# A change to a kernel

A Trainium2 kernel in raw Bass. Each change is traced through the code before it is run; then its result is given, and at the end why.

## The inputs

From the reference program:

~~~python
kernel_name = 'mk_flamingo_gated_d4_seqx_r8_f17b95'
~~~

The reference program's inputs, by name, type and shape:

~~~text
x: float32 [16, 64, 128]
ctx_1024: float32 [16, 64, 128]
mask_BxS_ff1: float32 [16, 64]
mask_BxS2_ik0: int32 [16, 64]
g_xattn: float32 [4]
g_ffn: float32 [4]
L0_ffn_gate_w: float32 [8, 128]
L0_ffn_gate_b: float32 [8]
L0_ffn_w1: float32 [8, 128, 512]
L0_ffn_b1: float32 [8, 512]
L0_ffn_w2: float32 [8, 512, 128]
L0_ffn_b2: float32 [8, 128]
L1_xattn_wq: float32 [128, 128]
L1_xattn_bq: float32 [128]
L1_xattn_wk: float32 [128, 128]
L1_xattn_bk: float32 [128]
L1_xattn_wv: float32 [128, 128]
L1_xattn_bv: float32 [128]
L1_xattn_wo: float32 [128, 128]
L1_xattn_bo: float32 [128]
L1_ffn_Wg: float32 [8, 128]
L1_ffn_W1: float32 [8, 352, 128]
L1_ffn_W2: float32 [8, 128, 352]
L1_ffn_W3: float32 [8, 352, 128]
L2_xattn_Ws: float32 [128, 128]
L2_xattn_W: float32 [128, 128]
L2_xattn_w: float32 [128, 1]
L2_xattn_b: float32 [1, 128]
L2_xattn_Wcw: float32 [1, 128]
L2_xattn_bcw: float32 [1]
L2_xattn_Wcb: float32 [1, 128]
L2_xattn_bcb: float32 [1]
L2_ffn_Wg: float32 [16, 128]
L2_ffn_W1: float32 [16, 128, 128]
L2_ffn_b1: float32 [16, 128]
L2_ffn_W2: float32 [16, 128, 128]
L2_ffn_b2: float32 [16, 128]
L2_ffn_W3: float32 [16, 128, 128]
L2_ffn_b3: float32 [16, 128]
L3_xattn_W_q: float32 [128, 128]
L3_xattn_W_k: float32 [128, 128]
L3_xattn_W_v: float32 [128, 128]
L3_xattn_W_o: float32 [128, 128]
L3_ffn_shared_up: float32 [1, 128, 512]
L3_ffn_shared_down: float32 [1, 512, 128]
L3_ffn_routed_up: float32 [8, 128, 512]
L3_ffn_routed_down: float32 [8, 512, 128]
L3_ffn_router_w: float32 [128, 8]
~~~

## The kernel

This version passes the check below. Parts that the changes do not touch are left out, as marked.

~~~python
import itertools
from contextlib import ExitStack
import numpy as np
import concourse.bass as bass
from concourse import mybir
F32 = mybir.dt.float32
F32R = mybir.dt.float32r
BF16 = mybir.dt.bfloat16
I32 = mybir.dt.int32
ACT = mybir.ActivationFunctionType
ALU = mybir.AluOpType
AX = mybir.AxisListType.X
P = 128
B, S = 16, 64
T = B * S
TILES = T // P
HALF = T // 2
HT = TILES // 2
HEADS, HD = 16, 8
PAIRS = B // 2
EPS = 1e-5
DECAY = 0.9
NEG = -1e30
class Moe:
    def __init__(self, layer, experts, hidden, gated, slots, topk, ahead, orders, routed=None):
# ... lines 26 to 29 left out
        self.up = hidden * (2 if gated else 1)
# ... lines 31 to 43 left out
    def index(self, e, t=None):
        return [i for i, s in enumerate(self.steps) if s[0] == e and (t is None or s[2] in (None, t))]
# ... lines 46 to 58 left out
    def who(self, step, quarters, t=None):
# ... lines 60 to 75 left out
def flamingo(nc, a, out):
    ctx = ExitStack()
    with ctx:
        def sb(name, shape, dt=F32):
            return ctx.enter_context(nc.sbuf_tensor(name, shape, dt))
        def sem(name):
            return ctx.enter_context(nc.semaphore(name))
        x = sb("x", [P, T])
        n = sb("n", [P, T])
        n_hi = sb("n_hi", [P, T], F32R)
        n_lo = sb("n_lo", [P, T], F32R)
        xc = sb("xc", [P, T])
        sq = sb("sq", [P, T])
# ... lines 89 to 104 left out
        g_sb = sb("g_sb", [P, 2, T])
        y_g = sb("y_g", [P, 2, T])
# ... lines 107 to 117 left out
        ident, cen_w, tg = packed["ident"], packed["cen"], packed["gates"]
# ... lines 119 to 125 left out
        ones_w = sb("ones_w", [P, P])
        starts = {e: sb(f"starts{e}", [P, TILES * e]) for e in (8, 16)}
        minus_half = sb("minus_half", [P, TILES])
        qmask = sb("qmask", [P, S], I32)
# ... lines 130 to 135 stand in the diff
        g_rows = [nc.dram_tensor(f"g_rows{m.layer}", (m.routed, T), F32, kind="Internal").ap() for m in MOES]
        mx = sb("mx", [P, 2, HEADS])
        rsum = sb("rsum", [P, 2, HEADS])
        ao = sb("ao", [P, 2, P])
        st2 = sb("st2", [P, 2, 8])
        ps = ctx.enter_context(nc.psum_tensor("ps", [P, 8, 512], F32))
        kexp = work[:, 0:4 * T].rearrange("p (b h k) -> p b h k", b=B, h=4)
        q_rows = work[:, 4 * T:6 * T].rearrange("p (r t) -> p r t", r=2)
        s_sub = work[:, 8 * T:10 * T].rearrange("p (r c) -> p r c", r=2)
        p_exp, p_tr = y_g, g_sb
        k_raw = g_sb
        qT, aoT = xc, sq
        SCB = (2, 0)
        DOTS = (6, 5)
# ... lines 150 to 152 left out
        KBANK = ({(t, r): 6 + r for t in range(2) for r in range(2)}, {(0, 0): 4, (0, 1): 4, (1, 0): 6, (1, 1): 6})
        VBANK = ((6, 7, 7, 7), (0, 1, 0, 1))
        ROWBANK = ((0, 1), (5, 7))
        QBANK, OBANK = (0, 6), (3, 7)
# ... lines 157 to 162 stand in the diff
        table = sb("table", [P, 1])
        h_part = [h_act[:, i // 2, (i % 2) * HALF:(i % 2 + 1) * HALF] for i in range(4)]
        h_part += [y_g[:, i // 2, (i % 2) * HALF:(i % 2 + 1) * HALF] for i in range(4)]
        values1 = vblk[0][:].rearrange("p b h c -> p (b h c)")
        h_part += [tile[:, i * HALF:(i + 1) * HALF] for tile, count in ((txt, 2), (kT[0], 2), (values1, 4)) for i in range(count)]
# ... lines 168 to 179 left out
            return cols(w_f32[:, 8 * P:16 * P] if e < 8 else diag, e, P)
        in_x, in_ctx = sem("in_x"), sem("in_ctx")
        in_pack = {name: sem(f"in_{name}") for name in (*PACKS, "mask")}
        consts = sem("consts")
# ... lines 184 to 190 stand in the diff
        once = {k: sem(f"rt_{k}") for k in ("logit", "cur", "e", "w", "gtr", "gT", "rows")}
        mo = [{k: sem(f"m{m.layer}_{k}") for k in ["hid", "act", "h_used", "whu", "wlu"] + ["mul"] * m.gated
              + ["wlu_first"] + (["scaled", "sel"] if m.layer == 2 else ["hi", "lo", "whd", "wld", "wld_first", "gate", "acc"]) + ["xn"] * (m.layer == 3)} for m in MOES]
        w_in = [[sem(f"w{m.layer}_in{u}") for u in range(m.slots if m.layer != 2 else 0)] for m in MOES]
        w2_up_in, w2_down_in = [sem(f"w2_up_in{u}") for u in range(4)], [sem(f"w2_down_in{u}") for u in range(2)]
        g_in = [sem(f"g_in{e}") for e in range(8)]
        s_out = sem("s_out")
        def route_view(name, width):
            return rt[name][:, 0:TILES * width].rearrange("p (c e) -> p c e", e=width)
        def linker(eng, s):
            count = [0]
            def link(ins):
                count[0] += 1
                ins.then_inc(s, 1)
                eng.wait_ge(s, count[0])
            return link
        def half(t):
            return slice(t * HALF, (t + 1) * HALF)
# ... lines 209 to 232 left out
            return range(2) if t is None else [t]
        POOL_SUMS = [g for g in range(2, 2 * B) if g % 2 == 0]
        def sum_of(g, features, part=slice(0, 32)):
            b, f = g // 2, (g // 2) % (B // 2) * S + 32 * (g % 2)
# ... lines 237 to 242 stand in the diff
        @block.sync
        def _(sp):
            sp.dma_start(x[:, :], a["xT"]).then_inc(in_x, 16)
            sp.dma_start(packed["p_first"][:, :], a["p_first"]).then_inc(in_pack["p_first"], 16)
# ... lines 247 to 262 left out
            def spread2(t, u):
# ... lines 264 to 267 left out
                rows = g_rows[2][es, half(t)]
                sp.dma_start(g_half[:, es], rows.unsqueeze(0).broadcast_to([P, *rows.shape])).then_inc(g_in[u], 16)
            def spread(m, e):
                sp.dma_start(g_all[:, e % 8], g_rows[m.layer][e:e + 1, :].broadcast_to([P, T])).then_inc(g_in[e % 8], 16)
            for m in MOES:
# ... lines 273 to 277 left out
                if m.layer == 2:
# ... lines 279 to 290 left out
                    sp.wait_ge(x2["bc"], 4)
# ... lines 292 to 294 left out
                    for t in range(2):
                        sp.wait_ge(once["gT"], nth(m, t))
                        sp.dma_start(g_rows[2][:, half(t)], gT[0:16, half(t)]).then_inc(once["rows"], 16)
                        sp.wait_ge(once["rows"], 16 * nth(m, t))
# ... lines 299 to 301 left out
                for e in range(m.slots):
                    if m.layer == 3 and e == 1:
                        sp.wait_ge(mo[2]["h_used"], MOES[2].index(7, 1)[0] + 1)
# ... lines 305 to 311 left out
                sp.dma_start(g_rows[m.layer], gT[0:m.routed, :]).then_inc(once["rows"], 16)
                sp.wait_ge(once["rows"], 16 * nth(m))
# ... lines 314 to 317 left out
            for t in range(2):
                sp.wait_ge(x_done[t], 8)
# ... lines 320 to 322 left out
        def _(pe):
            def keep_busy(count, bank):
                for _ in range(count):
                    pe.matmul(ps[:, bank], warm[:, 0:P], warm[:, :], start=True, stop=True)
            def norm_mean(j, t):
                if j:
# ... lines 329 to 335 stand in the diff
                mm.then_inc(ln["var"], 1)
# ... lines 337 to 347 stand in the diff
                for c in range(t * HT, (t + 1) * HT):
                    mm = pe.matmul(ps[:, bank, c * E:(c + 1) * E], n[:, c * P:(c + 1) * P], wg[m.layer], start=True, stop=True)
# ... lines 350 to 363 stand in the diff
                if t == 1 and i == 0:
                    pe.wait_ge(pre["kcp"], r + 1)
                if i == 1:
# ... lines 367 to 371 left out
            def prepare_values(i, q):
# ... lines 373 to 381 left out
                for b in range(4 * q, 4 * q + 4):
                    for h2 in range(2):
                        mm = pe.matmul(ps[h2 * S:(h2 + 1) * S, VBANK[i][q], (b % 4) * P:(b % 4 + 1) * P],
                                       ctxT[:, b * S:(b + 1) * S], w[:, 4], start=True, stop=True)
                mm.then_inc(pre["v"], 1)
# ... lines 387 to 390 left out
            def prepare_weighted():
                pe.wait_ge(x2["fb"], 1)
                for t in range(2):
                    mm = pe.matmul(ps[0:2, t], l2uvpad, ctxT[:, half(t)], start=True, stop=True)
                mm.then_inc(pre["uv"], 1)
            def queries(i, t):
# ... lines 397 to 399 left out
                pe.wait_ge(ln["n"], 2 * (2, 6)[i] + t + 1)
                pe.matmul(ps[:, QBANK[t]], w[:, 0], n[:, half(t)], start=True, stop=True)
                pe.matmul(ps[:, QBANK[t] + 1], w[:, 1], n[:, half(t)], start=True, stop=True).then_inc(at["q"], 1)
            def scores(i, p):
                g = PAIRS * i + p
                pe.wait_ge(at["q_rows_lo"], 2 * i + p // HT + 1)
                pe.wait_ge(at["q_rows_hi"], 2 * i + p // HT + 1)
# ... lines 407 to 409 left out
                for low in range(2):
                    cols = slice(256 * low, 256 * low + 256)
                    for top in range(2):
                        rows = slice(64 * top, 64 * top + 64)
                        for b in range(2):
                            c = p * P + b * S
                            mm = pe.matmul(ps[b * S:(b + 1) * S, SCB[p % 2] + top, cols], q_rows[rows, low, c:c + S],
                                           kexp[rows, 2 * p + b], start=True, stop=True)
                mm.then_inc(at["sc"], 1)
            def attention(i):
                w = (wqk1, wqk3)[i]
                base = PAIRS * i
                def turn(p):
                    g = base + p
                    pe.wait_ge(at["exp"], g + 1)
                    for hp in range(8):
                        if hp % 4 == 0 and g:
                            pe.wait_ge(at["trcp"], 2 * g - 1 + hp // 4)
                        mm = pe.transpose(ps[:, 4 + hp // 4, (hp % 4) * P:(hp % 4 + 1) * P],
                                          p_exp[:, p % 2, hp * P:(hp + 1) * P], ident)
                        if hp % 4 == 3:
                            mm.then_inc(at["tr"], 1)
                def values(p):
# ... lines 433 to 437 left out
                    for hp in range(8):
                        if hp % 4 == 0:
                            pe.wait_ge(at["trcp"], 2 * g + 1 + hp // 4)
                        for b in range(2):
                            mm = pe.matmul(ps[b * S:(b + 1) * S, 6, hp * 18:(hp + 1) * 18],
                                           p_tr[:, p % 2, hp * P + b * S:hp * P + (b + 1) * S],
                                           vblk[i][:, 2 * p + b, hp], start=True, stop=True)
                    mm.then_inc(at["pv"], 1)
                def turn_out(p):
# ... lines 447 to 450 left out
                    pe.transpose(ps[:, 7, 0:P], ao[:, p % 2], ident).then_inc(at["aot"], 1)
                def project(t):
                    pe.wait_ge(at["aocp"], base + HT * (t + 1))
# ... lines 454 to 503 left out
            def pair_sums():
                for g in range(2 * B):
# ... lines 506 to 540 left out
                    for q in range(4):
                        mm = pe.matmul(ps[32 * q:32 * q + 32, DOTS[g // B]], l2pad[:, 31 - g:63 - g],
                                       pairs[:, g % 6, q * 512:(q + 1) * 512], start=False, stop=(g % B == B - 1))
                    mm.then_inc(x2["dot"], 1)
            def moe(m, after={}):
                s, L = mo[m.layer], m.layer
                E = m.routed
# ... lines 548 to 550 left out
                def products(dst, e, lo, size, rows, hi, low, first=True, last=True):
                    passes = [(w_hi, hi), (w_hi, low), (w_lo, hi)]
                    for c, (wt, mv) in enumerate(passes):
                        for i in range(len(dst)):
                            mm = pe.matmul(dst[i], wap(wt, e, lo, size, rows), mv[i],
                                           start=(first and c == 0), stop=(last and c == 2))
                    return mm
                def up(step):
                    e, k, t = m.steps[step]
                    if step == m.index(e)[0]:
                        low_ready(pe, m, e, "u")
                    if L == 2 and step == 16:
                        pe.wait_ge(ln["lo"], 2 * L + 2)
                    if not m.gated:
                        if m.freed(step):
                            pe.wait_ge(s["act"], m.freed(step))
                        f, size = m.chunks[k]
                        q = quarter(m, step)
                        mm = products([ps[0:size, q + i] for i in range(len(halves_of(t)))], e, f, size, P,
                                      [n_hi[:, half(i)] for i in halves_of(t)], [n_lo[:, half(i)] for i in halves_of(t)])
                        mm.then_inc(s["hid"], 1)
                        return
                    sl = step % 2
                    if step >= 2:
                        pe.wait_ge(s["mul"], step - 1)
                    if L == 2:
                        for i in range(2):
                            hi, lo = (w[:, i * P:(i + 1) * P] for w in (up2_hi(e), up2_lo(e)))
                            dst = ps[:, 2 * sl + i]
                            pe.matmul(dst, hi, n_hi[:, half(t)], start=True, stop=False)
                            pe.matmul(dst, hi, n_lo[:, half(t)], start=False, stop=False)
                            mm = pe.matmul(dst, lo, n_hi[:, half(t)], start=False, stop=True)
                        mm.then_inc(s["hid"], 1)
                        return
                    f, size = m.chunks[k]
                    for i in range(2):
                        mm = products([ps[0:size, 2 * sl + i]], e, i * m.hidden + f, size, P, [n_hi[:, half(t)]], [n_lo[:, half(t)]])
                    mm.then_inc(s["hid"], 1)
                def down(step):
# ... lines 590 to 597 left out
                    pe.wait_ge(s["lo"], step + 1)
# ... lines 599 to 612 left out
                    products([ps[:, acc + i] for i in halves_of(t)], e, m.up + k * P, P, size, hv[0], hv[1], **ends).then_inc(s["h_used"], 1)
                def turn_gates(ts=(0, 1)):
                    pe.wait_ge(once["w"], nth(m, ts[0]))
                    w = route_view("w", E)
                    for t in ts:
                        for c in range(HT):
                            mm = pe.transpose(ps[0:E, 6 + t, c * P:(c + 1) * P], w[:, t * HT + c], ident)
                    mm.then_inc(once["gtr"], 1)
# ... lines 621 to 623 left out
                def spread_gate(step):
# ... lines 625 to 629 left out
                    pe.matmul(ps[:, 6 + step % 2], ident[0:E, e:e + 1].broadcast_to([E, P]), gT[0:E, half(t)], start=True, stop=True).then_inc(s["sel"], 1)
                if L == 2:
                    for g in pair_sums():
                        if g == 29:
                            pe.wait_ge(ln["lo"], 2 * L + 1)
                            up(0)
                        if g == 30:
                            pe.wait_ge(x2["sumA"], own_sums(2 * B - 1))
                            up(1)
                    turn_gates((0,))
                    keep_busy(14, 4)
                    up(2)
                    out_bias(0)
                    up(3)
                    weights_out(1, 0)
                    weights_out(1, 1)
                    up(4)
                    norm_mean(5, 1)
                    up(5)
                    norm_var(5, 1)
                    up(6)
                    up(7)
                    norm_spread(5, 1)
                    up(8)
                    up(9)
                    logits(m, 1)
                    up(10)
                    spread_gate(0)
                    up(11)
                    spread_gate(1)
                    for step in range(12, m.ahead):
                        up(step)
# ... lines 662 to 671 stand in the diff
                    up(0)
# ... lines 673 to 681 stand in the diff
                for step in range(m.total):
                    for later in range(m.ahead_of(step - 1), m.ahead_of(step)):
                        up(later)
                    down(step)
# ... lines 686 to 705 left out
            for t in range(2):
                norm_mean(0, t)
            for t in range(2):
                norm_var(0, t)
            for t in range(2):
                norm_spread(0, t)
            pe.wait_ge(in_ctx, 16)
            pe.wait_ge(in_pack["p_attn1"], 16)
            prepare_values(0, 0)
            prepare_values(0, 1)
            pe.wait_ge(ln["xc"], 2)
            norm_mean(1, 0)
# ... lines 718 to 732 stand in the diff
            def first_features():
                pe.wait_ge(mo[1]["mul"], MOES[1].total)
                features(0)
            moe(MOES[1], {42: [lambda: norm_mean(4, 0)], 43: [lambda: norm_var(4, 0)], 44: [lambda: norm_spread(4, 0)], 46: [first_features]})
            moe(MOES[2], {19: [lambda: norm_mean(6, 0)], 21: [lambda: norm_var(6, 0)], 24: [lambda: norm_spread(6, 0)], 28: [lambda: queries(1, 0)]})
            attention(1)
            norm_rest(7)
            moe(MOES[3])
# ... lines 741 to 757 stand in the diff
            def load_table(function):
                act.activation(table[:, :], minus_half[:, 0:1], function)
            def copy_values(i, q):
# ... lines 761 to 763 left out
                for h2 in range(2):
                    rows = slice(64 * h2, 64 * h2 + 64)
                    src = ps[rows, VBANK[i][q]].rearrange("p (b h c d) -> p (b h) c d", b=4, h=8, c=2)[:, :, h2]
                    dst = vblk[i][rows, 4 * q:4 * q + 4].rearrange("p b h (c d) -> p (b h) c d", c=2)[:, :, h2, 0:8]
                    ins = act.copy(dst, src)
                ins.then_inc(pre["vcp"], 1)
            def copy_keys(i, t, r):
# ... lines 771 to 774 left out
                else:
                    act.copy(dst, src).then_inc(pre["kcp"], 1)
            def split_hi_up(m, e):
                s, u = mo[m.layer], e % m.slots
                if m.layer == 2:
                    act.wait_ge(w2_up_in[e // 4], 16)
                    act.copy(up2_hi(e), up2_f32(e)).then_inc(s["whu"], 1)
# ... lines 782 to 786 left out
                act.copy(w_hi[:, o:o + m.up], w_f32[:, o:o + m.up]).then_inc(s["whu"], 1)
            def split_hi_down(m, e):
# ... lines 789 to 792 left out
                act.copy(w_hi[:, o + m.up:o + m.width], w_f32[:, o + m.up:o + m.width]).then_inc(s["whd"], 1)
# ... lines 794 to 805 left out
            def expand_keys(i, t, h):
# ... lines 807 to 810 left out
                ins = act.activation(kexp[:, 8 * t:8 * t + 8, h], src, ACT.Copy, scale=hmask[:, h:h + 1])
                if h == 3:
                    ins.then_inc(at["kexp"], 2)
            def attention(i):
                base = PAIRS * i
                def out_copy(p):
                    act.wait_ge(at["aot"], base + p + 1)
                    if i == 0:
                        ins = act.activation(aoT[:, p * P:(p + 1) * P], ps[:, 7, 0:P], ACT.Identity, bias=abias[:, 6:7])
                    else:
                        ins = act.copy(aoT[:, p * P:(p + 1) * P], ps[:, 7, 0:P])
                    ins.then_inc(at["aocp"], 1)
# ... lines 823 to 826 left out
                for p in range(PAIRS):
# ... lines 828 to 835 left out
                    for hh in range(2):
# ... lines 837 to 839 left out
                        act.copy(p_tr[:, p % 2, half(hh)], ps[:, 4 + hh]).then_inc(at["trcp"], 1)
# ... lines 841 to 851 left out
            def weights_tanh(t):
                act.wait_ge(x2["wb"], t + 1)
                for r in range(2):
                    ins = act.activation(stp[:, 2 + r], stp[:, r], ACT.Tanh, bias=l2b[:, 1 + r:2 + r])
                ins.then_inc(x2["tw"], 1)
            def pair_sums():
                def copy_features(t):
                    act.wait_ge(x2["feat"], t + 2)
                    act.copy(xc[:, half(t)], ps[:, FEAT_COPY[t]]).then_inc(x2["fb"], 1)
                def first_tanh():
                    for part in range(2):
                        act.wait_ge(x2["sumA"], part + 1)
                        dst = pairs[:, 0, 1024 * part:1024 * part + 1024]
                        ins = act.activation(dst, dst, ACT.Tanh, bias=l2b[:, 0:1])
                    ins.then_inc(x2["tanh"], 1)
# ... lines 867 to 872 left out
                for g in range(1, 2 * B):
# ... lines 874 to 888 left out
                    if g in POOL_SUMS:
                        act.wait_ge(x2["sumB"], POOL_SUMS.index(g) + 1)
# ... lines 891 to 893 left out
            def first_routing():
                E = MOES[2].routed
# ... lines 896 to 898 left out
            def moe(m, after={}):
                s, L = mo[m.layer], m.layer
                E = m.routed
# ... lines 902 to 909 left out
                def hidden(step):
                    e, k, t = m.steps[step]
                    act.wait_ge(s["hid"], step + 1)
                    if not m.gated:
                        if m.freed(step):
                            act.wait_ge(s["lo"], m.freed(step))
# ... lines 916 to 921 left out
                    if step >= parts:
                        act.wait_ge(s["h_used" if L == 2 else "lo"], step - parts + 1)
# ... lines 924 to 926 left out
                def high(step):
                    if not m.gated:
# ... lines 929 to 931 left out
                        act.copy(places(h_hi, m, step), places(h_act, m, step)).then_inc(s["hi"], 1)
# ... lines 933 to 938 left out
                    act.copy(h_hi[0:size, (step % 4) // 2, half(step % 2)], src).then_inc(s["hi"], 1)
                def copy_gates(t=0):
                    act.wait_ge(once["gtr"], nth(m, t))
                    if L == 2:
                        act.copy(gT[0:E, half(t)], ps[0:E, 6 + t]).then_inc(once["gT"], 1)
                    else:
                        act.copy(gT[0:E, :], ps[0:E, 6:8].rearrange("p a c -> p (a c)")).then_inc(once["gT"], 1)
# ... lines 946 to 950 left out
                if L == 2:
# ... lines 952 to 970 left out
                    norm_high(5, 1)
# ... lines 972 to 990 left out
                    norm_square(6, 0)
                    norm_copy(6, 0)
                    query_rows(1, 0)
# ... lines 994 to 1000 stand in the diff
                    if not m.gated:
# ... lines 1002 to 1007 stand in the diff
                        routing()
                    if step == 8:
                        copy_gates()
# ... lines 1011 to 1020 left out
            for t in range(2):
                norm_square(0, t)
            act.wait_ge(in_ctx, 16)
            for t in range(2):
                act.activation(diag[:, half(t)], ctxT[:, half(t)], ACT.Square).then_inc(pre["kv"], 1)
                norm_copy(0, t)
            split_hi_up(MOES[0], 0)
            copy_values(0, 0)
            copy_values(0, 1)
            norm_square(1, 0)
            norm_copy(1, 0)
# ... lines 1032 to 1039 stand in the diff
            copy_keys(0, 1, 1)
            split_hi_down(MOES[0], 1)
            heads = {step: [lambda h=h: expand_keys(0, 0, h)] for h, step in enumerate((17, 20, 23, 26))}
            moe(MOES[0], {**heads, 41: [lambda: norm_square(2, 0)], 42: [lambda: norm_copy(2, 0)], 43: [lambda: load_table(ACT.Exp)]})
# ... lines 1044 to 1047 left out
            moe(MOES[1], {45: [lambda: norm_square(4, 0)], 46: [lambda: norm_copy(4, 0)], 48: [lambda: load_table(ACT.Exp)]})
            pair_sums()
            moe(MOES[2])
            attention(1)
            norm_rest(7)
            moe(MOES[3])
        @block.vector
# ... lines 1055 to 1068 stand in the diff
                tmp = ps[:, banks + 1].rearrange("p (b s) -> p b s", s=S)
                b0 = abias[:, bias:bias + 1] if bias is not None else 0.0
                b1 = abias[:, bias + 1:bias + 2] if bias is not None else 0.0
                dve.scalar_tensor_tensor(v, ps[:, banks].rearrange("p (b s) -> p b s", s=S), b0, bcast(rope[:, tab], 1, 8), ALU.add, ALU.mult)
                link(dve.scalar_tensor_tensor(tmp, tmp, b1, bcast(rope[:, tab + 1], 1, 8), ALU.add, ALU.mult))
                return dve.tensor_tensor(v, v, tmp, ALU.add)
            def turn_keys(i, t, part):
                dst, by_cos, by_sin = (v[:, half(t)].rearrange("p (b s) -> p b s", s=S) for v in (kT[i], k_raw[:, 0], k_raw[:, 1]))
                if part == 0:
                    dve.wait_ge(pre["kcp"], 4 * i + 2 * t + 2)
                    link(dve.tensor_tensor(dst, by_cos, bcast(rope[:, 2], 1, 8), ALU.mult))
                elif part == 1:
                    link(dve.tensor_tensor(by_sin, by_sin, bcast(rope[:, 3], 1, 8), ALU.mult))
                else:
                    dve.tensor_tensor(dst, dst, by_sin, ALU.add).then_inc(pre["k"], 1)
            def query_rows(i, t):
# ... lines 1085 to 1087 left out
                dve.tensor_scalar(q_rows[:, 0, half(t)], qT[:, half(t)], rmask[:, 0:1], None, ALU.mult).then_inc(at["q_rows_lo"], 1)
            def attention(i):
                base = PAIRS * i
                def soft(p):
# ... lines 1092 to 1098 left out
                    dve.tensor_tensor(s_sub[:, p % 2].rearrange("p (h k) -> p h k", k=S), sc, bcast(mx[:, p % 2], 2, S),
                                      ALU.subtract).then_inc(at["sub"], 1)
                def output(p):
# ... lines 1102 to 1107 left out
                    dve.tensor_tensor(ao[:, p % 2].rearrange("p (h d) -> p h d", d=HD), o[:, :, 0:HD], bcast(rsum[:, p % 2], 2, HD),
                                      ALU.mult).then_inc(at["ao"], 1)
                def update(t):
                    dve.wait_ge(at["proj"], 2 * i + t + 1)
                    bo = abias[:, 5:6] if i == 0 else 0.0
                    dve.scalar_tensor_tensor(x[:, half(t)], ps[:, OBANK[t]], bo, x[:, half(t)], ALU.add, ALU.add).then_inc(x_done[t], 1)
# ... lines 1114 to 1135 left out
            def softmax(t):
                dve.wait_ge(x2["dot"], B * (t + 1))
                link(dve.tensor_reduce(st2[:, 0], dots(t), AX, ALU.max))
                dve.tensor_tensor(dots(t), dots(t), bcast(st2[:, 0], 2, S), ALU.subtract).then_inc(x2["soft"], 1)
# ... lines 1140 to 1143 left out
            def weigh(t):
# ... lines 1145 to 1148 left out
                dve.tensor_tensor(stp[:, 0:2], stp[:, 0:2], bcast(st2[:, 1], 1, 2), ALU.mult).then_inc(x2["wb"], 1)
            def scale_rows(t):
                dve.wait_ge(x2["tw"], t + 1)
                rows = slice(t * P // 2, (t + 1) * P // 2)
                link(dve.tensor_scalar(stp[:, 0:2], stp[:, 2:4], tg[:, 2:3], None, ALU.mult))
                for r in range(2):
                    dve.tensor_tensor((diag, sq)[r][:, half(t)].rearrange("p (c f) -> p c f", f=8), bcast(perm[:, rows], 2, 8),
                                      bcast(stp[:, r], 1, P // 2), ALU.mult).then_inc(x2["d"], 1)
            def update(t):
                dve.wait_ge(x2["bc"], 2 * t + 1)
                link(dve.tensor_tensor(ps[:, ROWBANK[t][0]], n[:, half(t)], ps[:, ROWBANK[t][0]], ALU.mult))
                link(dve.tensor_tensor(x[:, half(t)], x[:, half(t)], ps[:, ROWBANK[t][0]], ALU.add))
                dve.wait_ge(x2["bc"], 2 * t + 2)
                dve.tensor_tensor(x[:, half(t)], x[:, half(t)], ps[:, ROWBANK[t][1]], ALU.add).then_inc(x_done[t], 1)
            def pair_sums():
# ... lines 1164 to 1169 left out
                def copy_value(q):
                    dve.wait_ge(pre["v"], 4 + q + 1)
                    for h2 in range(2):
                        rows = slice(64 * h2, 64 * h2 + 64)
                        src = ps[rows, VBANK[1][q]].rearrange("p (b h c d) -> p (b h) c d", b=4, h=8, c=2)[:, :, h2]
                        dst = vblk[1][rows, 4 * q:4 * q + 4].rearrange("p b h (c d) -> p (b h) c d", c=2)[:, :, h2, 0:8]
                        ins = dve.tensor_copy(dst, src)
                    ins.then_inc(pre["vcp"], 1)
# ... lines 1178 to 1226 left out
            def top(cur, count, width, chosen, between, tiles):
# ... lines 1228 to 1230 left out
                for c in range(c1 - c0):
                    ins = dve.max(top8[:, c], cur[:, c])
# ... lines 1233 to 1262 left out
                    link(dve.tensor_tensor(same, same, bcast(packed["before"], 1, c1 - c0), ALU.mult))
# ... lines 1264 to 1317 left out
            def moe(m, after={}, between={}):
                s, L = mo[m.layer], m.layer
                E = m.routed
# ... lines 1321 to 1328 left out
                def scale(step):
# ... lines 1330 to 1337 left out
                    dve.tensor_tensor(h, h, g_half[:, e], ALU.mult).then_inc(s["scaled"], 1)
                def low(step):
                    dve.wait_ge(s["hi"], step + 1)
                    if m.gated:
                        size = m.chunks[m.steps[step][1]][1]
                        hi, lo = (h[0:size, (step % 4) // 2, half(step % 2)] for h in (h_hi, h_lo))
                        src = h_part[step % parts][0:size]
                    else:
                        hi, lo, src = (places(h, m, step) for h in (h_hi, h_lo, h_act))
                    dve.tensor_tensor(lo, src, hi.bitcast(F32), ALU.subtract).then_inc(s["lo"], 1)
                def gate(e, t=None):
# ... lines 1349 to 1353 left out
                    if L == 0:
                        dve.scalar_tensor_tensor(dst, yy, moe_bias[0][:, e, 4:5], g, ALU.add, ALU.mult).then_inc(s["gate"], 1)
                    else:
                        dve.tensor_tensor(dst, yy, g, ALU.mult).then_inc(s["gate"], 1)
                def accumulate(e):
# ... lines 1359 to 1363 left out
                    dve.tensor_tensor(x[:, :], x[:, :], y_g[:, e % 2], ALU.add).then_inc(s["acc"], 1)
                def differences():
# ... lines 1366 to 1371 left out
                    dve.tensor_tensor(route_view("cur", E), lg, bcast(rt_m[:, 3, 0:TILES], 2, E), ALU.subtract).then_inc(once["cur"], 1)
# ... lines 1373 to 1378 left out
                if L == 2:
# ... lines 1380 to 1382 left out
                    def add(t):
                        dve.wait_ge(s["h_used"], m.last_of(t))
                        dve.tensor_tensor(x[:, half(t)], ps[:, 4 + t], x[:, half(t)], ALU.add).then_inc(x_done[t], 1)
# ... lines 1386 to 1443 left out
                def advance():
                    step = next(steps)
                    if m.gated:
                        if step < m.total:
                            product(step)
                        for more in between.get(step, ()):
                            more()
                        if step >= 2:
                            low(step - 1)
                        next_weights(step, 2, 5)
# ... lines 1454 to 1459 stand in the diff
                    for more in after.get(step, ()):
                        more()
# ... lines 1462 to 1478 stand in the diff
                while advance() + 1 < m.total + m.gated:
                    pass
            dve.memset(var_w[:, :], 1.0 / P)
# ... lines 1482 to 1489 left out
            for t in range(2):
                norm_eps(0, t)
            for t in range(2):
                dve.wait_ge(pre["kv"], t + 1)
                link(dve.tensor_tensor_scan(h_act[:, 1, half(t)], h_act[:, 0, half(t)], diag[:, half(t)], 0.0, ALU.mult, ALU.add))
                norm_out(0, t)
                dve.wait_ge(tg_ready, 1)
                dve.wait_ge(ln["n"], t + 1)
                link(dve.scalar_tensor_tensor(n[:, half(t)], n[:, half(t)], tg[:, 0:1], h_act[:, 1, half(t)], ALU.mult, ALU.mult))
                dve.tensor_tensor(x[:, half(t)], x[:, half(t)], n[:, half(t)], ALU.add).then_inc(x_done[t], 1)
            norm_eps(1, 0)
            def first_output():
                dve.tensor_scalar(wqk1[:, 5], wqk1[:, 5], tg[:, 1:2], None, ALU.mult).then_inc(pre["wo"], 1)
                dve.tensor_scalar(abias[:, 5:6], abias[:, 4:5], tg[:, 1:2], None, ALU.mult)
            def second_output():
                dve.wait_ge(in_pack["p_rest"], 16)
                dve.tensor_scalar(wqk3[:, 5], wqk3[:, 5], tg[:, 3:4], None, ALU.mult).then_inc(pre["wo"], 1)
            def mask_bias():
                dve.wait_ge(in_pack["mask"], 16)
                link(dve.tensor_scalar(mbias[:, 0], qmask[:, :], -1.0, 1.0, ALU.mult, ALU.add))
                dve.tensor_scalar(mbias[:, 1], mbias[:, 0], NEG, None, ALU.mult).then_inc(consts, 1)
# ... lines 1511 to 1523 left out
        def _(pool):
            link = linker(pool, pool_link)
            def norm_power(j, t):
                r = slice(t * HT, (t + 1) * HT)
                pool.wait_ge(ln["eps"], 2 * j + t + 1)
                pool.tensor_tensor(rstd[:, r], var_eps[:, r], minus_half[:, r], ALU.pow).then_inc(ln["rstd"], 1)
            def low_weights(m, e, part):
# ... lines 1531 to 1533 left out
                pool.tensor_tensor(w_lo[:, o + c0:o + c1], w_f32[:, o + c0:o + c1], w_hi[:, o + c0:o + c1].bitcast(F32),
                                   ALU.subtract).then_inc(s[f"wl{part}_first"], 1)
# ... lines 1536 to 1539 left out
            def low_up2(e):
                pool.wait_ge(mo[2]["whu"], e + 1)
                pool.tensor_tensor(up2_lo(e), up2_f32(e), up2_hi(e).bitcast(F32), ALU.subtract).then_inc(mo[2]["wlu_first"], 1)
            def pair_sums():
                for g in POOL_SUMS:
# ... lines 1545 to 1551 left out
                    pool.tensor_tensor(*sum_of(g, xc[:, half(g // B)]), ALU.add).then_inc(x2["sumB"], 1)
            for i in range(2):
                link(pool.memset(vblk[i][:].rearrange("p b h c -> p (b h c)"), 0.0))
                for h2 in range(2):
                    ones = vblk[i][64 * h2:64 * h2 + 64].rearrange("p b h (c d) -> p (b h) c d", c=2)[:, :, h2, 8:9]
                    ins = pool.memset(ones, 1.0)
                    if i + h2 < 2:
                        link(ins)
            ins.then_inc(zeros, 1)
# ... lines 1561 to 1601 left out
    c["before"] = np.tile(np.tril(np.ones((4, 4), np.float32), -1).reshape(1, 16), (P, 1))
# ... lines 1603 to 1609 left out
def kernel(**inputs):
# ... lines 1611 to 1614 left out
    def rows(v):
# ... lines 1616 to 1660 left out
~~~

## The check

Each version is built for the chip and then run in the instruction-level simulator with its race detector on. The run must end, and the outputs must be finite and agree with the reference within bounds. A version can fail by a data race, a semaphore race, a deadlock, NaN or inf, wrong values, a read of memory that it has not written, or a refusal by the build. The simulator fills memory that was never written with NaN and refuses most reads of bytes that still belong to an earlier tile.

## Change 1, to the kernel above

~~~diff
--- before.py
+++ after.py
@@ -130,6 +130,9 @@
         mbias = sb("mbias", [P, 2, S])
         var_eps = sb("var_eps", [P, TILES])
         rstd = sb("rstd", [P, TILES])
+        bn = sb("bn", [P, HT, 6])
+        mv = sb("mv", [P, HT, 2])
+        n_rows = sq[:, HALF:T]
         rt = {k: sb(f"rt_{k}", [P, TILES * 16]) for k in ("lg", "cur", "e", "top8", "above", "equal", "rank", "chosen", "w")}
         rt_m = sb("rt_m", [P, 4, 4 * TILES])
         gT = sb("gT", [16, T])
@@ -157,6 +160,8 @@
         LNBANK = {(j, t): (t, 2 + t, 4 + t) for j in range(8) for t in range(2)}
         LNBANK.update({(j, t): (4 + t, 6 + t, 4 + t) for j in (2, 4) for t in range(2)})
         LNBANK.update({(5, 1): (5, 7, 5), (2, 1): (6, 7, 6), (6, 0): (6, 7, 6), (6, 1): (6, 7, 6)})
+        TURNED = [(j, 1) for j in (1, 3, 7)]
+        SPREAD = [(j, t) for j in range(8) for t in range(2) if (j, t) not in TURNED]
         pairs = work[:, 0:12 * T].rearrange("p (r c) -> p r c", r=6)
         g_all = work[:, 4 * T:12 * T].rearrange("p (e t) -> p e t", e=8)
         g_half = work[:, 4 * T:12 * T].rearrange("p (e t) -> p e t", e=16)
@@ -184,7 +189,7 @@
         tg_ready, zeros = sem("tg_ready"), sem("zeros")
         dve_link, pool_link = sem("dve_link"), sem("pool_link")
         x_done = [sem("x_done0"), sem("x_done1")]
-        ln = {k: sem(f"ln_{k}") for k in ("mean", "xc", "sq", "var", "eps", "rstd", "bc", "n", "hi", "lo")}
+        ln = {k: sem(f"ln_{k}") for k in ("mean", "xc", "sq", "var", "eps", "rstd", "bc", "turn", "rows", "back", "n", "hi", "lo")}
         pre = {k: sem(f"pre_{k}") for k in ("kv", "scan", "proj", "k", "v", "vcp", "kcp", "txt", "txtcp", "uv", "uvcp", "uv_dram", "uv_in", "wo")}
         at = {k: sem(f"at_{k}") for k in ("q", "qT", "q_rows_lo", "q_rows_hi", "kexp", "sc", "max", "sub", "exp", "tr", "trcp", "pv", "ao", "aot", "aocp", "proj")}
         x2 = {k: sem(f"x2_{k}") for k in ("feat", "fb", "sumA", "sumB", "tanh", "dot", "soft", "exp", "wb", "tw", "d", "bc")}
@@ -237,6 +242,8 @@
             count = part.stop - part.start
             return (pairs[:, g % 6].rearrange("p (f s) -> p f s", s=S)[:, part], bcast(features[:, f + part.start:f + part.stop], 2, S),
                     bcast(txt[:, b * S:(b + 1) * S], 1, count))
+        def nth_norm(j, t):
+            return (TURNED if (j, t) in TURNED else SPREAD).index((j, t)) + 1
         def own_sums(g):
             return g + 2 - len([p for p in POOL_SUMS if p <= g])
         block = ctx.enter_context(nc.Block())
@@ -329,7 +336,7 @@
                     pe.wait_ge(x_done[t], j)
                 pe.matmul(ps[:, LNBANK[j, t][0]], cen_w, x[:, half(t)], start=True, stop=True).then_inc(ln["mean"], 1)
             def norm_var(j, t):
-                pe.wait_ge(ln["sq"], 2 * j + t + 1)
+                pe.wait_ge(ln["sq"], nth_norm(j, t))
                 for i in range(HT):
                     c = t * HT + i
                     mm = pe.matmul(ps[:, LNBANK[j, t][1], i:i + 1], sq[:, c * P:(c + 1) * P], var_w[:, :], start=True, stop=True)
@@ -337,11 +344,21 @@
             def norm_spread(j, t):
                 pe.wait_ge(ln["rstd"], 2 * j + t + 1)
                 if LNBANK[j, t][2] == LNBANK[j, t][0]:
-                    pe.wait_ge(ln["xc"], 2 * j + t + 1)
+                    pe.wait_ge(ln["xc"], nth_norm(j, t))
                 for i in range(HT):
                     c = t * HT + i
                     mm = pe.matmul(ps[:, LNBANK[j, t][2], i * P:(i + 1) * P], rstd[:, c:c + 1].broadcast_to([P, P]), ident, start=True, stop=True)
                 mm.then_inc(ln["bc"], 1)
+            def norm_turn(j):
+                pe.wait_ge(x_done[1], j)
+                for i in range(HT):
+                    mm = pe.transpose(ps[:, 5, i * P:(i + 1) * P], x[:, HALF + i * P:HALF + (i + 1) * P], ident)
+                mm.then_inc(ln["turn"], 1)
+            def norm_back(j):
+                pe.wait_ge(ln["rows"], nth_norm(j, 1))
+                for i in range(HT):
+                    mm = pe.transpose(ps[:, 5, i * P:(i + 1) * P], n_rows[:, i * P:(i + 1) * P], ident)
+                mm.then_inc(ln["back"], 1)
             def logits(m, t):
                 E, bank = m.routed, 6 + (t if m.layer == 2 else 0)
                 pe.wait_ge(ln["n"], 2 * (2 * m.layer + 1) + t + 1)
@@ -350,14 +367,12 @@
                 mm.then_inc(once["logit"], 1)
             def norm_rest(j):
                 norm_spread(j, 0)
-                norm_mean(j, 1)
+                norm_turn(j)
                 if j == 3:
                     prepare_text(0, 7)
                 else:
                     keep_busy(2, 7)
                 logits(MOES[j // 2], 0)
-                norm_var(j, 1)
-                pe.wait_ge(ln["xc"], 2 * j + 2)
             def prepare_keys(i, t, r):
                 if i == 0 and t == 0:
                     pe.wait_ge(pre["vcp"], r + 1)
@@ -662,10 +677,10 @@
                 elif L == 1:
                     pe.wait_ge(ln["lo"], 2 * L + 1)
                     up(0)
-                    norm_spread(3, 1)
                     up(1)
+                    norm_back(3)
+                    up(2)
                     logits(m, 1)
-                    up(2)
                     pe.wait_ge(ln["lo"], 2 * L + 2)
                 else:
                     pe.wait_ge(ln["lo"], 2 * L + 1)
@@ -673,9 +688,8 @@
                     up(1)
                     if L == 0:
                         prepare_values(0, 2)
-                    else:
-                        norm_spread(7, 1)
                     up(2)
+                    norm_back(2 * L + 1)
                     up(3)
                     logits(m, 1)
                     pe.wait_ge(ln["lo"], 2 * L + 2)
@@ -718,15 +732,13 @@
             prepare_keys(0, 0, 0)
             norm_var(1, 0)
             prepare_keys(0, 0, 1)
-            norm_mean(1, 1)
+            norm_turn(1)
             norm_spread(1, 0)
-            norm_var(1, 1)
             prepare_keys(0, 1, 0)
             prepare_keys(0, 1, 1)
-            norm_spread(1, 1)
             pe.wait_ge(pre["kcp"], 3)
             logits(MOES[0], 0)
-            pe.wait_ge(ln["xc"], 4)
+            pe.wait_ge(ln["xc"], 3)
             moe(MOES[0], {36: [lambda: norm_mean(2, 0)], 37: [lambda: norm_var(2, 0)], 39: [lambda: norm_spread(2, 0)], 41: [lambda: queries(0, 0)]})
             attention(0)
             norm_rest(3)
@@ -741,17 +753,19 @@
         @block.scalar
         def _(act):
             def norm_square(j, t):
-                act.wait_ge(ln["mean"], 2 * j + t + 1)
+                act.wait_ge(ln["mean"], nth_norm(j, t))
                 act.activation(sq[:, half(t)], ps[:, LNBANK[j, t][0]], ACT.Square).then_inc(ln["sq"], 1)
             def norm_copy(j, t):
                 act.copy(xc[:, half(t)], ps[:, LNBANK[j, t][0]]).then_inc(ln["xc"], 1)
             def norm_high(j, t):
                 act.wait_ge(ln["n"], 2 * j + t + 1)
                 act.copy(n_hi[:, half(t)], n[:, half(t)]).then_inc(ln["hi"], 1)
+            def norm_turned(j):
+                act.wait_ge(ln["back"], nth_norm(j, 1))
+                act.copy(n_hi[:, half(1)], ps[:, 5]).then_inc(ln["hi"], 1)
+                act.copy(n[:, half(1)], ps[:, 5]).then_inc(ln["n"], 1)
             def norm_rest(j):
                 norm_high(j, 0)
-                norm_square(j, 1)
-                norm_copy(j, 1)
                 if j == 3:
                     act.wait_ge(pre["txt"], 1)
                     act.copy(txt[:, half(0)], ps[:, 7]).then_inc(pre["txtcp"], 1)
@@ -994,7 +1008,6 @@
                     return
                 hidden(0)
                 high(0)
-                norm_high(2 * L + 1, 1)
                 for step in range(1, m.total + m.gated):
                     if step < m.total:
                         hidden(step)
@@ -1002,6 +1015,8 @@
                         high(step)
                     elif step >= 2:
                         high(step - 1)
+                    if step == 1:
+                        norm_turned(2 * L + 1)
                     if L == 0 and step in (1, 4):
                         copy_values(0, 2 + step // 4)
                     if step == 3:
@@ -1032,8 +1047,6 @@
             copy_keys(0, 0, 0)
             split_hi_down(MOES[0], 0)
             copy_keys(0, 0, 1)
-            norm_square(1, 1)
-            norm_copy(1, 1)
             split_hi_up(MOES[0], 1)
             norm_high(1, 0)
             copy_keys(0, 1, 0)
@@ -1055,14 +1068,32 @@
         def _(dve):
             link = linker(dve, dve_link)
             def norm_eps(j, t):
-                dve.wait_ge(ln["var"], 2 * j + t + 1)
+                dve.wait_ge(ln["var"], nth_norm(j, t))
                 dve.tensor_scalar(var_eps[:, t * HT:(t + 1) * HT], ps[:, LNBANK[j, t][1], 0:HT], EPS, None, ALU.add).then_inc(ln["eps"], 1)
             def norm_out(j, t):
-                dve.wait_ge(ln["bc"], 2 * j + t + 1)
-                dve.wait_ge(ln["xc"], 2 * j + t + 1)
+                dve.wait_ge(ln["bc"], nth_norm(j, t))
+                dve.wait_ge(ln["xc"], nth_norm(j, t))
                 dve.tensor_tensor(n[:, half(t)], xc[:, half(t)], ps[:, LNBANK[j, t][2]], ALU.mult).then_inc(ln["n"], 1)
+            def norm_stats(j):
+                dve.wait_ge(ln["turn"], nth_norm(j, 1))
+                for i in range(HT):
+                    ins = dve.bn_stats(bn[:, i], ps[:, 5, i * P:(i + 1) * P])
+                link(ins)
+                for i in range(HT):
+                    ins = dve.bn_aggr(mv[:, i], bn[:, i])
+                link(ins)
+                dve.tensor_scalar(var_eps[:, HT:], mv[:, :, 1], EPS, None, ALU.add).then_inc(ln["eps"], 1)
+            def norm_rows(j):
+                dve.wait_ge(ln["rstd"], 2 * j + 2)
+                for i in range(HT):
+                    ins = dve.tensor_scalar(n_rows[:, i * P:(i + 1) * P], ps[:, 5, i * P:(i + 1) * P],
+                                            mv[:, i, 0:1], rstd[:, HT + i:HT + i + 1], ALU.subtract, ALU.mult)
+                ins.then_inc(ln["rows"], 1)
             def norm_low(j, t):
                 dve.wait_ge(ln["hi"], 2 * (j // 2) + t + 1)
+                if (j, t) in TURNED:
+                    dve.tensor_tensor(n_lo[:, half(t)], ps[:, 5], n_hi[:, half(t)].bitcast(F32), ALU.subtract).then_inc(ln["lo"], 1)
+                    return
                 dve.tensor_tensor(n_lo[:, half(t)], n[:, half(t)], n_hi[:, half(t)].bitcast(F32), ALU.subtract).then_inc(ln["lo"], 1)
             def rotate(dst, t, banks, tab, bias):
                 v = dst[:, half(t)].rearrange("p (b s) -> p b s", s=S)
@@ -1454,6 +1485,7 @@
                     else:
                         low(step)
                         if L == 3 and step == 9:
+                            dve.wait_ge(ln["n"], 2 * 7 + 2)
                             dve.scalar_tensor_tensor(x[:, :], n[:, :], tg[:, 7:8], x[:, :], ALU.mult, ALU.add).then_inc(s["xn"], 1)
                         next_weights(step, 2, 6)
                     sums(step)
@@ -1462,17 +1494,13 @@
                     return step
                 norm_out(j, 0)
                 norm_low(j, 0)
-                norm_eps(j, 1)
+                norm_stats(j)
+                advance()
+                norm_rows(j)
                 if m.gated:
-                    advance()
-                    norm_out(j, 1)
                     low(0)
-                    norm_low(j, 1)
-                    advance()
-                else:
-                    norm_out(j, 1)
-                    advance()
-                    norm_low(j, 1)
+                advance()
+                norm_low(j, 1)
                 differences()
                 route(m, advance)
                 weigh_chosen(m, advance)
~~~

### Trace

1. Hunks in order.
- New SBUF `bn` [128,4,6] and `mv` [128,4,2]. `n_rows` aliases `sq[:, 512:1024]`.
- `TURNED` = (1,1),(3,1),(7,1). `SPREAD` = the other 13.
- New semaphores `turn`, `rows`, `back`; new `nth_norm`.
- PE: waits on `sq` and `xc` are renumbered. `norm_turn` and `norm_back` write bank 5. `norm_rest`, the moe prologues and the start drop mean/var/spread of the turned halves; the last `xc` wait goes from 4 to 3.
- ACT: `norm_turned` replaces square, copy and high. It runs at step 1.
- DVE: `norm_stats`, `norm_rows`, a second form of `norm_low`, a wait on `n` >= 16 at L == 3, and a new prologue order.

2. Are the renumbered counters consistent? `SPREAD` runs (0,0),(0,1),(1,0),(2,0),(2,1),(3,0),(4,0),(4,1),(5,0),(5,1),(6,0),(6,1),(7,0). First trips: (1,0) waits for 3 on mean, sq, var, bc and xc, after two increments from norm 0. Middle: (3,0) waits for 6, since (1,1) no longer increments. Last: (7,0) waits for 13. The start's `pe.wait_ge(ln["xc"], 3)` matches. `turn`, `rows` and `back` take 1, 2, 3. Waits in left-out lines cannot be judged. The printed ones agree.

3. `eps`, `rstd`, `n`, `hi` and `lo` keep two per norm. For j=1 `norm_eps(1,0)` gives eps 3 and `norm_stats` gives 4. Pool turns these into rstd 3 and 4, and `norm_rows` waits for 2*1+2 = 4. For j=7 the waits are 16.

4. `ln["n"]` now has increments from both DVE and ACT. Can a wait be met by the wrong one? Value 3 comes from `norm_out(1,0)` on DVE. `norm_rows` follows it on DVE, `rows` lets PE run `norm_back`, and `back` lets ACT make value 4. Value 5, from `norm_out(2,0)`, needs `xc` 4 from ACT's `norm_copy(2,0)`, which is issued and completed after `norm_turned(1)`. The same chain holds around 8 and 16. The increments are ordered.

5. Who wrote `n_rows` and who still reads it? For j=1, `norm_square(0,1)` wrote this half and `norm_var(0,1)` read it before x_done[1] reached 1. For j=3 and 7 it holds `aoT`, read by the projection. DVE's `update(1)` waits for `proj` before x_done, and `norm_turn` follows x_done. DVE writes the half before `rows`, and PE reads it after. Later square writes follow a later `mean`, which PE produces after `norm_back`. The alias is clean.

6. Operands. Each `pe.transpose` moves a [128,128] fp32 block through `ident`, and four blocks make 512 fp32, one bank. `bn_stats` reads 128 PSUM features and `bn` has six values per block. `bn_aggr` follows `link(ins)`, and another link precedes `mv[:, :, 1]`, shape [128,4], equal to `var_eps[:, 4:]`. The scalars in `norm_rows` are fp32 [128,1]. Subtract then multiply gives (x-mean)*rstd, with population variance like the 1/P weights. Each DVE instruction takes at most one PSUM tensor. SBUF growth is 4*(24+8) = 128 bytes per partition.

7. Bank 5 against PE's writes. `norm_turn(1)` follows x_done[1] >= 1, after `norm_out(0,1)` read the bank. For j=3 and 7, ACT's `trcp` reads of banks 4 and 5 precede the values, output and x_done. `norm_back` waits for `rows`, after both DVE readers. Later `down` writes: PE passes `logits(m,1)`, which waits for `n` from ACT's last copy, and then `lo` 2L+2, from DVE's read. Both readers precede any later write.

8. The removed `xc` wait in `norm_rest` also guarded bank 0 against `up(0)`. That step waits for `lo` 2L+1. `norm_low(j,0)` comes after `norm_out(j,0)`, which waited for `xc`. Banks 1 and 3 no longer hold norm (j,1). The guard is still there through DVE.

9. Deadlock, gated L=1. PE runs `up(0)`, `up(1)`, then `norm_back(3)`. DVE runs stats, `advance()` with product 0, then rows; product 0 needs only ACT's hidden(0). ACT's high(0) needs that product. ACT then runs hidden(1), served by up(1), and `norm_turned`. PE's up(2) needs mul 1, already given. DVE's low(0) and product 1 are served, then `norm_low`. For ungated L=0, ACT needs up(0) and up(1) before `norm_turned`; PE runs these, `prepare_values(0, 2)` and `up(2)` ahead of `norm_back`. DVE's low(0) and low(1) come from high(0) and high(1), both ahead of `norm_turned` on ACT. The inner waits of `prepare_values` are not printed; the printed part forms no cycle.

10. Do ACT and DVE meet in bank 5? ACT:
`act.copy(n_hi[:, half(1)], ps[:, 5]).then_inc(ln["hi"], 1)`
`act.copy(n[:, half(1)], ps[:, 5]).then_inc(ln["n"], 1)`
DVE:
`dve.wait_ge(ln["hi"], 2 * (j // 2) + t + 1)` and then `dve.tensor_tensor(n_lo[:, half(t)], ps[:, 5], ...)`.
At j=1 the first copy makes hi = 2, which releases DVE's whole-bank read. ACT's second whole-bank read is next in its queue. `norm_low` does not wait for `n` 4, and ACT does not wait for `lo` 2. For j=3 the pair hangs on hi 4, for j=7 on hi 8, again with no `n` wait on DVE. Bytes are identical and both are reads, so values cannot be corrupted by ordinary ordering. The Trainium skill's PSUM page, however, counts ACT-read with DVE-read in one bank and quadrant as PSUM_COLLISION, and asks for a semaphore by bank. Both cover all four quadrants. The former `norm_low` read SBUF `n`, so this pair is new.

11. The n readers: `logits(m,1)` waits for `n`, and the L=3 residual gained `n` >= 16. ACT's write of `n` half 1 follows PE's earlier queries through `back`. No other fault appears.

12. Forecast: dataflow, counts and progress hold. The open pair is ACT's second copy of bank 5 beside DVE's `norm_low`, unordered on every schedule and likely to overlap, since one event releases both. Whether the detector treats read against read as a bank conflict is the remaining doubt; by the chip's rule it is one. The first failure expected is a PSUM bank conflict at j=1.

Verdict before the run: it fails with a data race (chance of passing: 40 in 100).

### Result

The version failed with a data race.

~~~text
PsumBankConflict: PSUM bank conflict (core 0): DVE READ(ps) and the earlier Activation READ(ps) both use PSUM bank 5, partitions 0-31, and nothing orders them: the earlier instruction is Activation instruction #29 and engine DVE is only synchronized with Activation instructions through #28.
Prior Instruction I-3547 : ACT TensorCopy out=[dt.float32@n_set+512:[[1024, 128], [1, 512]]] in=[dt.float32@ps_set+2560:[[4096, 128], [1, 512]]]  update:S[ln_n]++1
Current Instruction I-5008 : DVE TensorTensor wait:S[ln_hi]>=2 out=[dt.float32r@n_lo_set+512:[[1024, 128], [1, 512]]] in=[dt.float32@ps_set+2560:[[4096, 128], [1, 512]], dt.float32@n_hi_set+512:[[1024, 128], [1, 512]]] op=AluOpType.subtract  update:S[ln_lo]++1
~~~

## Trying a fix

Step 10 found it: I-3547 is the n copy in `norm_turned(1)`, reading `ps[:, 5]`, and I-5008 is the read in `norm_low(1, 1)`, whose `ln_hi` >= 2 covers only the copy before it. DVE must also wait for `n` 4, 8 and 16; `norm_low` serves all three.

~~~diff
--- before.py
+++ after.py
@@ -1093,4 +1093,5 @@
                 dve.wait_ge(ln["hi"], 2 * (j // 2) + t + 1)
                 if (j, t) in TURNED:
+                    dve.wait_ge(ln["n"], 2 * j + t + 1)
                     dve.tensor_tensor(n_lo[:, half(t)], ps[:, 5], n_hi[:, half(t)].bitcast(F32), ALU.subtract).then_inc(ln["lo"], 1)
                     return
~~~

The new wait puts the second ACT copy before the DVE read of bank 5 at j = 1, 3 and 7. ACT waits for nothing between its two copies, so no cycle arises, and the next `n` increment comes from DVE after this wait. The counts 4, 8 and 16 fit two increments per norm. A second fault may have been hidden, in a left-out bank assignment or in the values of the new statistics path; that is the smaller risk. Chance of passing: 82 in 100.

The patched version passed the check.

The pass confirms that the wait for `n` closes the conflict; the patched version was not run on a chip. It cures the fault and gives up only the overlap of the second ACT copy with DVE's read. Swapping the two copies in `norm_turned`, so that `hi` comes last, would likely serve too. "the next `n` increment comes from DVE after this wait" fails at j = 7: 16 is the last count.

## Why change 1 failed

The deciding rule is that two engines must be ordered on one PSUM bank and quadrant even when both only read. It is in the message and in the Trainium skill's PSUM page, which measured ScalarE-read with VectorE-read as an error, with mostly wrong data. A chip would raise that error if the reads overlap (not run). Before the change `norm_high` and `norm_low` both read `n` in SBUF, so neither touched a bank.

The trace in hindsight. The forecast was right. Step 10 decided it and holds: it quoted both ACT copies and the DVE wait, and noted the missing wait for `n`. The recount agrees: 13 spread norms, waits 3, 6 and 13, `n` waits 4, 8 and 16, and 96 + 32 = 128 bytes.

Step 3 is too broad for `hi` and `lo`: they rise twice per odd norm only, as the wait with `j // 2` shows. Step 7 took it that no `up` between `norm_back` and `logits(m, 1)` writes bank 5; for the layers without gating its banks come from `quarter`, which is left out. Step 9 rested partly on left-out lines, among them the waits inside `prepare_values`, the gated part of `high` and DVE's `product`. Step 2 left unprinted waits open. The result settles the doubt of step 12: the checker does count read against read as a bank conflict. The pass of the patched version supports the renumbered counters and the progress argument in the simulator.

To carry over. When a change makes two engines access one PSUM bank and quadrant, check that the later access waits for the other engine's last earlier access there, not just for the increment that makes the operand ready; two reads that overlap also collide.
